# A change to a kernel

A Trainium2 kernel in raw Bass. Each change is traced through the code before it is run; then its result is given, and at the end why.

## The reference

~~~python
import numpy as np
import jax
import jax.numpy as jnp
def _softmax(x, axis=-1):
    return jax.nn.softmax(x, axis=axis)
def _gelu(x):
    return jax.nn.gelu(x, approximate=True)
def _silu(x):
    return jax.nn.silu(x)
def _sigmoid(x):
    return jax.nn.sigmoid(x)
def _layernorm(x, axis=-1, eps=1e-05):
    m = jnp.mean(x, axis=axis, keepdims=True)
    v = jnp.var(x, axis=axis, keepdims=True)
    return (x - m) / jnp.sqrt(v + eps)
def _scatter_add(tgt, idx, src, axis=0):
    return tgt.at[idx].add(src)
def _segment_sum(src, seg, n):
    return jax.ops.segment_sum(src, seg, n)
kernel_name = 'mk_macaron_d1_jaxref_r8_b718cc'
def setup_inputs(seed: int=0):
    np.random.seed(seed)
    _w = jnp.asarray
    def _L0_attn_setup():
        import jax, jax.numpy as jnp
        import numpy as np
        import math
        D_MODEL = 128
        N_HEADS = 16
        D_HEAD = D_MODEL // N_HEADS
        MAX_SEQ_LEN = 256
        BASE = 10000.0
        def _rope_tables(L):
            pos = jnp.arange(L, dtype=jnp.float32)[:, None]
            freqs = jnp.exp(-math.log(BASE) * jnp.arange(0, D_HEAD, 2, dtype=jnp.float32) / D_HEAD)
            angles = pos * freqs
            return (jnp.sin(angles), jnp.cos(angles))
        def _apply_rope(x, sin, cos):
            s = sin[None, :, None, :]
            c = cos[None, :, None, :]
            x_even, x_odd = (x[..., ::2], x[..., 1::2])
            rot_even = x_even * c - x_odd * s
            rot_odd = x_even * s + x_odd * c
            return jnp.stack([rot_even, rot_odd], axis=-1).reshape(x.shape)
        key = jax.random.key(seed)
        k0, k1, k2, k3, k4 = jax.random.split(key, 5)
        B, L = (2, 256)
        scale = 1.0 / math.sqrt(D_MODEL)
        return {'x': jax.random.normal(k0, (B, L, D_MODEL), dtype=jnp.float32), 'W_q': jax.random.normal(k1, (D_MODEL, D_MODEL), dtype=jnp.float32) * scale, 'W_k': jax.random.normal(k2, (D_MODEL, D_MODEL), dtype=jnp.float32) * scale, 'W_v': jax.random.normal(k3, (D_MODEL, D_MODEL), dtype=jnp.float32) * scale, 'W_o': jax.random.normal(k4, (D_MODEL, D_MODEL), dtype=jnp.float32) * scale}
    _L0_attn_in = _L0_attn_setup()
    def _L0_ffn_setup():
        import jax, jax.numpy as jnp
        import numpy as np
        B, S, H, F, E = (1, 256, 128, 256, 8)
        def _swiglu(x, wg, wu, wd):
            return jax.nn.silu(x @ wg.T) * (x @ wu.T) @ wd.T
        key = jax.random.key(seed)
        ks = jax.random.split(key, 8)
        sc = 1.0 / np.sqrt(H)
        scf = 1.0 / np.sqrt(F)
        return {'hidden_states': jax.random.normal(ks[0], (B, S, H), jnp.float32), 'gate_w': jax.random.normal(ks[1], (E, H), jnp.float32) * sc, 'shared_gate': jax.random.normal(ks[2], (F, H), jnp.float32) * sc, 'shared_up': jax.random.normal(ks[3], (F, H), jnp.float32) * sc, 'shared_down': jax.random.normal(ks[4], (H, F), jnp.float32) * scf, 'r_gate': jax.random.normal(ks[5], (E, F, H), jnp.float32) * sc, 'r_up': jax.random.normal(ks[6], (E, F, H), jnp.float32) * sc, 'r_down': jax.random.normal(ks[7], (E, H, F), jnp.float32) * scf}
    _L0_ffn_in = _L0_ffn_setup()
    _d = {'L0_attn_x': _L0_attn_in['x'], 'L0_attn_W_q': _L0_attn_in['W_q'], 'L0_attn_W_k': _L0_attn_in['W_k'], 'L0_attn_W_v': _L0_attn_in['W_v'], 'L0_attn_W_o': _L0_attn_in['W_o'], 'L0_ffn_gate_w': _L0_ffn_in['gate_w'], 'L0_ffn_shared_gate': _L0_ffn_in['shared_gate'], 'L0_ffn_shared_up': _L0_ffn_in['shared_up'], 'L0_ffn_shared_down': _L0_ffn_in['shared_down'], 'L0_ffn_r_gate': _L0_ffn_in['r_gate'], 'L0_ffn_r_up': _L0_ffn_in['r_up'], 'L0_ffn_r_down': _L0_ffn_in['r_down']}
    _x0 = _d['L0_attn_x']
    _d['L0_attn_x'] = jax.random.normal(jax.random.fold_in(jax.random.key(seed), 1), (8, 256, 128), dtype=_x0.dtype)
    del _x0
    return _d
def reference(L0_attn_x, L0_attn_W_q, L0_attn_W_k, L0_attn_W_v, L0_attn_W_o, L0_ffn_gate_w, L0_ffn_shared_gate, L0_ffn_shared_up, L0_ffn_shared_down, L0_ffn_r_gate, L0_ffn_r_up, L0_ffn_r_down):
    def _L0_attn_ref(x, W_q, W_k, W_v, W_o):
        import jax, jax.numpy as jnp
        import numpy as np
        import math
        D_MODEL = 128
        N_HEADS = 16
        D_HEAD = D_MODEL // N_HEADS
        MAX_SEQ_LEN = 256
        BASE = 10000.0
        def _rope_tables(L):
            pos = jnp.arange(L, dtype=jnp.float32)[:, None]
            freqs = jnp.exp(-math.log(BASE) * jnp.arange(0, D_HEAD, 2, dtype=jnp.float32) / D_HEAD)
            angles = pos * freqs
            return (jnp.sin(angles), jnp.cos(angles))
        def _apply_rope(x, sin, cos):
            s = sin[None, :, None, :]
            c = cos[None, :, None, :]
            x_even, x_odd = (x[..., ::2], x[..., 1::2])
            rot_even = x_even * c - x_odd * s
            rot_odd = x_even * s + x_odd * c
            return jnp.stack([rot_even, rot_odd], axis=-1).reshape(x.shape)
        B, L, _ = x.shape
        sin, cos = _rope_tables(L)
        q = (x @ W_q.T).reshape(B, L, N_HEADS, D_HEAD)
        k = (x @ W_k.T).reshape(B, L, N_HEADS, D_HEAD)
        v = (x @ W_v.T).reshape(B, L, N_HEADS, D_HEAD)
        q = _apply_rope(q, sin, cos)
        k = _apply_rope(k, sin, cos)
        scores = jnp.einsum('blhd,bshd->bhls', q, k) / math.sqrt(D_HEAD)
        weights = jax.nn.softmax(scores, axis=-1)
        out = jnp.einsum('bhls,bshd->blhd', weights, v).reshape(B, L, D_MODEL)
        return out @ W_o.T
    def _L0_ffn_ref(hidden_states, gate_w, shared_gate, shared_up, shared_down, r_gate, r_up, r_down):
        import jax, jax.numpy as jnp
        import numpy as np
        B, S, H, F, E = (1, 256, 128, 256, 8)
        def _swiglu(x, wg, wu, wd):
            return jax.nn.silu(x @ wg.T) * (x @ wu.T) @ wd.T
        b, s, h = hidden_states.shape
        x = hidden_states.reshape(-1, h)
        shared_out = _swiglu(x, shared_gate, shared_up, shared_down)
        logits = x @ gate_w.T
        top_id = jnp.argmax(logits, axis=-1)
        score = jax.nn.sigmoid(jnp.max(logits, axis=-1))
        xs = x * score[:, None]
        def body(acc, ws):
            wg, wu, wd, e = ws
            xe = jnp.where((top_id == e)[:, None], xs, 0.0)
            return (acc + _swiglu(xe, wg, wu, wd), None)
        acc0 = jnp.zeros_like(x)
        routed_out, _ = jax.lax.scan(body, acc0, (r_gate, r_up, r_down, jnp.arange(E)))
        return (shared_out + routed_out).reshape(b, s, h)
    x = L0_attn_x
    x = x + 0.5 * _L0_ffn_ref(_layernorm(x, axis=-1), L0_ffn_gate_w, L0_ffn_shared_gate, L0_ffn_shared_up, L0_ffn_shared_down, L0_ffn_r_gate, L0_ffn_r_up, L0_ffn_r_down)
    x = x + _L0_attn_ref(_layernorm(x, axis=-1), L0_attn_W_q, L0_attn_W_k, L0_attn_W_v, L0_attn_W_o)
    x = x + 0.5 * _L0_ffn_ref(_layernorm(x, axis=-1), L0_ffn_gate_w, L0_ffn_shared_gate, L0_ffn_shared_up, L0_ffn_shared_down, L0_ffn_r_gate, L0_ffn_r_up, L0_ffn_r_down)
    return x
_drawn_inputs = setup_inputs
def setup_inputs(seed=0):
    import zlib
    import numpy as np
    out = dict(_drawn_inputs(seed))
    spreads = {}
    factors = {}
    for name, (base, spread) in spreads.items():
        noise = np.random.default_rng([zlib.crc32(name.encode()), seed]).standard_normal(out[name].shape)
        drawn = base * np.exp(spread * noise) if base else spread * noise
        out[name] = jnp.asarray(drawn.astype(out[name].dtype))
    for name, factor in factors.items():
        out[name] = (out[name] * factor).astype(out[name].dtype)
    return out
~~~

## The kernel

This version passes the check below. Parts that the changes do not touch are left out, as marked.

~~~python
from contextlib import ExitStack
import concourse.bass as bass
from concourse import mybir
from concourse.alu_op_type import AluOpType as ALU
import numpy as np
ACT = mybir.ActivationFunctionType
AX = mybir.AxisListType
F32 = mybir.dt.float32
BF16 = mybir.dt.bfloat16
I32 = mybir.dt.int32
U32 = mybir.dt.uint32
P = 128
D = 128
B, L = 8, 256
H, DH = 16, 8
F = 256
E = 8
N = B * L
TILES = N // P
CHUNK = 4
CHUNKS = TILES // CHUNK
# ... lines 22 to 29 stand in the diff
PIECES = [(0, 2), (2, 4), (4, 8), (8, 12), (12, 14), (14, TILES)]
LOAD_OF = [k for k, (j0, j1) in enumerate(LOADS) for j in range(j0, j1)]
ROW = D + 1
EPS = 1e-5
KROWS = 64
MCOL = 6 * DH
QUADS = H // 4
def build(nc, x_in, wqkv_in, wo_in, wgate_in, shgu_in, shdn_in, rgu_in, rdn_in, tab_in, tabb_in, out):
    ctx = ExitStack()
    with ctx:
        def sb(name, shape, dt):
            return ctx.enter_context(nc.sbuf_tensor(name, shape, dt))
        def sem(name):
            return ctx.enter_context(nc.semaphore(name))
        def sems(name, n):
            return [sem(f"{name}{i}") for i in range(n)]
        x = sb("x", [P, TILES, D], F32)
        wqkv = sb("wqkv", [D, 3 * D], F32)
# ... lines 48 to 50 left out
        shdn = sb("shdn", [P, 2, D], F32)
# ... lines 52 to 65 left out
        tile_row = tab[:, o:o + SLOT_TILES]
        o += SLOT_TILES
# ... lines 68 to 97 left out
        ended = sb("ended", [1, SLOT_TILES, 3 * E], F32)
        expertf = sb("expertf", [1, SLOT_TILES], F32)
        expert = sb("expert", [1, SLOT_TILES], I32)
        xs = sb("xs", [P, TILES, ROW], F32)
        sgate = sb("sgate", [P, 2, 512], F32)
        sh = sb("sh", [P, 2, 2, 512], F32)
        xg = sb("xg", [P, SLOT_TILES, ROW], F32)
        spare = sb("spare", [P, SLOT_TILES], I32)
# ... lines 106 to 109 left out
        ys = sb("ys", [P, SLOT_TILES, D], F32)
        yg = xs[:, :, 0:D]
        xs_dram = nc.dram_tensor("xs_sorted", (SLOT_TILES * P, ROW), F32, kind="Internal").ap()
        xs_slots = xs_dram.rearrange("(j p) d -> p j d", p=P)
        y_dram = nc.dram_tensor("y_by_token", (N + SLOT_TILES * P, D), F32, kind="Internal").ap()
        stats2 = sb("stats2", [P, 2, 6], F32)
        meanvar2 = sb("meanvar2", [P, 2, 2, 2], F32)
        rstd2 = sb("rstd2", [P, 2, 2], F32)
        xn2 = sb("xn2", [P, 2, 2, D], F32)
        xnT2 = sb("xnT2", [D, 2, L], F32)
        rc = sb("rc", [P, 2, 2 * D], F32)
        rs = sb("rs", [P, 2, 2 * D], F32)
        rot = sb("rot", [P, 2, 2 * D], F32)
        rem = sb("rem", [P, 2, 2 * D], F32)
        parts = [sb(f"parts{u}", [P, 2, 2, H, KROWS], BF16) for u in range(2)]
        qT = [sb(f"qT{u}", [P, H // 2, L], BF16) for u in range(2)]
        kT = [sb(f"kT{u}", [P, H // 2, 2, L], BF16) for u in range(2)]
        vstage = sb("vstage", [P, 2, 2, D], F32)
        vx = [sb(f"vx{u}", [P, 2, H, 32], F32) for u in range(2)]
        negmax = sb("negmax", [P, 2, 2, H], F32)
        mrem = sb("mrem", [P, 2, H // 2], F32)
        probs = sb("probs", [P, 8, 2 * L], F32)
        pvs = sb("pvs", [P, 2, L], F32)
        rden = sb("rden", [P, 16, 2], F32)
        oatt = sb("oatt", [P, 2, D], F32)
# ... lines 135 to 141 stand in the diff
        def logits_of(n, b):
            s = STEP[n][b]
            return logits_bank[n][b][:, 0:(s.stop - s.start) * E]
        def turned_bank(n, c):
            return bank[2 * n + c % 2]
        x_loaded = sems("x_loaded", CHUNKS)
        gate_loaded = sem("gate_loaded")
        tab_loaded, shw_loaded, rw_loaded, aw_loaded = (sem(n) for n in ("tab_loaded", "shw_loaded", "rw_loaded", "aw_loaded"))
        consts_set, slots_set, slots_cleared = sem("consts_set"), sem("slots_set"), sem("slots_cleared")
        ln_stats, ln_rstd, xn_ready = sem("ln_stats"), sem("ln_rstd"), sem("xn_ready")
        xT_filled, xT_copied = sem("xT_filled"), sem("xT_copied")
        lg_filled = sem("lg_filled")
        top_ready, tanh_ready, score_ready, onehot_ready = (sem(n) for n in ("top_ready", "tanh_ready", "score_ready", "onehot_ready"))
        rank_filled, slot_ready = sem("rank_filled"), sem("slot_ready")
        xs_ready, scattered = sems("xs_ready", 2), sems("scattered", 2)
        expert_ready = sem("expert_ready")
        sg_filled, su_filled, ssilu, sh_ready, sy_filled, sy_added = (sem(n) for n in ("sg_filled", "su_filled", "ssilu", "sh_ready", "sy_filled", "sy_added"))
        xg_loaded = sems("xg_loaded", len(LOADS))
        gT_filled, gT_copied, gu_filled, rsilu, rh_ready = (sem(n) for n in ("gT_filled", "gT_copied", "gu_filled", "rsilu", "rh_ready"))
        hT_filled, hT_copied, ry_filled, ys_ready = (sem(n) for n in ("hT_filled", "hT_copied", "ry_filled", "ys_ready"))
        y_scattered, y_loaded = sems("y_scattered", 2), sems("y_loaded", len(PIECES))
        ffn_added, out_stored = sem("ffn_added"), sem("out_stored")
        dve_step, pool_step = sem("dve_step"), sem("pool_step")
        uses = ["qa", "ka", "qkv0", "qkv1", "back", "mb", "qb", "kb", "oT", "wo", "ma", "xT"]
        lag = dict(qa=1, ka=1, qkv0=2, qkv1=2, back=-1, mb=0, qb=1, kb=1, oT=-1, wo=-1, ma=1, xT=3)
        filled = {n: sem("filled_" + n) for n in uses}
        emptied = {n: sem("emptied_" + n) for n in uses}
        a_stats, a_rstd, a_xn = sem("a_stats"), sem("a_rstd"), sem("a_xn")
        roped, rotated, part1, rem_ready, part2, part3, vx_ready = (sem(n) for n in ("roped", "rotated", "part1", "rem_ready", "part2", "part3", "vx_ready"))
        s_filled, s_reduced, m_split = sem("s_filled"), sem("s_reduced"), sem("m_split")
# ... lines 172 to 178 stand in the diff
            def note(self, ins):
                ins.then_inc(self.s, 1)
                self.n += 1
            def link(self, ins):
                ins.then_inc(self.s, 1)
                self.n += 1
                self.eng.wait_ge(self.s, self.n)
        HH = H // 2
        AHEAD = 4
        class Turn:
            def __init__(self, i):
                self.i, self.u, self.v = i, i % 2, 1 - i % 2
                has = lambda k: 0 <= i + k < B
                self.e, self.m, self.pr, self.nx, self.nx2, self.f = (has(k) for k in (0, 1, 2, 3, 4, -1))
            def unit(self, n):
                k = n + H - HH + AHEAD
                b, half, k = (self.i + k // H, k % H // HH, k % HH)
                return (b, half, k) if 0 <= b < B else None
# ... lines 197 to 201 left out
        def attention(turn, i0=-2):
            for i in range(i0, B + 1):
                turn(Turn(i))
        def routed(turn):
            for j in range(-1, SLOT_TILES + 1):
                turn(j, j % 2, lambda d, j=j: 0 <= j + d < SLOT_TILES)
        block = ctx.enter_context(nc.Block())
        @block.sync
        def _(sp):
            xv = x_in.rearrange("p (c i d) -> c p i d", i=CHUNK, d=D)
            sp.dma_start(x[:, 0:CHUNK, :], xv[0]).then_inc(x_loaded[0], 16)
            sp.dma_start(x[:, CHUNK:2 * CHUNK, :], xv[1]).then_inc(x_loaded[1], 16)
            sp.dma_start(tab[:], tab_in).then_inc(tab_loaded, 16)
            sp.dma_start(tabb[:], tabb_in).then_inc(tab_loaded, 16)
            sp.dma_start(wgate[:], wgate_in).then_inc(gate_loaded, 16)
            for c in range(2, CHUNKS):
                sp.dma_start(x[:, c * CHUNK:(c + 1) * CHUNK, :], xv[c]).then_inc(x_loaded[c], 16)
# ... lines 219 to 225 stand in the diff
            sp.dma_start(wo[:], wo_in).then_inc(aw_loaded, 16)
            for n in range(2):
                for k, (j0, j1) in enumerate(LOADS):
                    if k == 0:
                        sp.wait_ge(scattered[0], 16 * sum(FIRST[:n + 1]))
                    if j0 == (0, SURE)[n]:
                        sp.wait_ge(scattered[1], 16 * sum(TILES - f for f in FIRST[:n + 1]))
                    sp.dma_start(xg[:, j0:j1, :], xs_slots[:, j0:j1, :]).then_inc(xg_loaded[k], 16)
                if n == 0:
                    for k in range(len(LOADS)):
                        sp.wait_ge(xg_loaded[k], 16)
                    sp.dma_start(xs_slots[:, :, D:ROW].bitcast(I32), spare[:].unsqueeze(2), allow_slow_non_contiguous=True).then_inc(slots_cleared, 16)
                yv = y_dram[0:N, :].rearrange("(p i) d -> p i d", i=TILES)
                for k, (i0, i1) in enumerate(PIECES):
                    if i0 == 0:
                        sp.wait_ge(y_scattered[0], 16 * sum(HOME[:n + 1]))
                    if i0 == FIRST[n]:
                        sp.wait_ge(y_scattered[1], 16 * sum(SLOT_TILES - h for h in HOME[:n + 1]))
                    sp.dma_start(yg[:, i0:i1, :], yv[:, i0:i1, :]).then_inc(y_loaded[k], 16)
            ov = out.rearrange("p (i d) -> p i d", d=D)
            for i0, i1 in PIECES:
                sp.wait_ge(ffn_added, TILES + i1)
                sp.dma_start(ov[:, i0:i1, :], x[:, i0:i1, :]).then_inc(out_stored, 16)
            sp.wait_ge(out_stored, 16 * len(PIECES))
        @block.gpsimd
        def _(pool):
            g = nc.gpsimd
            st = Steps(pool, pool_step)
            g.memset(neghalf[:], -0.5).then_inc(consts_set, 1)
            pool.wait_ge(consts_set, 1)
# ... lines 256 to 259 left out
                g.tensor_tensor(rstd[:, s], rstd[:, s], neghalf[:, s], ALU.pow).then_inc(ln_rstd, 1)
            def scatter(n, b, tiles):
                pool.wait_ge(slot_ready, 2 * n + b + 1)
                pool.wait_ge(slots_cleared, 16 * (n + 1))
                first = STEP[n][b].start
                done = sum(STEP[m][b].stop - STEP[m][b].start for m in range(n))
                for i in tiles:
                    pool.wait_ge(xs_ready[b], done + i - first + 1)
                    g.indirect_dma_start(
                        xs_dram, bass.IndirectOffsetOnAxis(ap=slot[:, i:i + 1], axis=0), xs[:, i, :], None,
                        bounds_check=SLOT_TILES * P - 1, oob_is_err=False).then_inc(scattered[b], 16)
            def scatter_results(n):
                for j in range(SLOT_TILES):
                    pool.wait_ge(xg_loaded[LOAD_OF[j]], 16 * (n + 1))
                    pool.wait_ge(ys_ready, n * SLOT_TILES + j + 1)
                    g.indirect_dma_start(
                        y_dram, bass.IndirectOffsetOnAxis(ap=xg[:, j, D:ROW].bitcast(U32), axis=0), ys[:, j, :], None,
                        bounds_check=N + SLOT_TILES * P - 1, oob_is_err=False).then_inc(y_scattered[int(j >= HOME[n])], 16)
# ... lines 278 to 284 stand in the diff
            scatter(0, 1, range(FIRST[0], TILES))
            pool.wait_ge(fills_set, 4)
            for u in range(2):
                v5 = vx[u][:].rearrange("p t (f s g) c -> p (t f) s g c", f=2, s=2)
                for s_ in range(2):
                    g.memset(v5[:, :, s_, :, 16 + s_:17 + s_], 1.0).then_inc(consts_set, 1)
                g.memset(parts[u][:, :, 1, :, MCOL:MCOL + 3], 1.0).then_inc(consts_set, 1)
            def turn(T, piece=None):
                i, u, v = T.i, T.u, T.v
                def split_max(b, half):
                    w, h0 = b % 2, half * HH
                    if b == 0:
                        pool.wait_ge(m_split, 1)
                    pool.wait_ge(s_reduced, H * b + HH * half + HH)
                    m = negmax[:, w, :, h0:h0 + HH]
                    mc = [parts[w][:, :, 0, h0:h0 + HH, MCOL + k] for k in range(3)]
                    st.link(g.tensor_copy(mc[0], m))
                    st.link(g.tensor_tensor(mrem[:], m, mc[0], ALU.subtract))
# ... lines 303 to 307 left out
                def rotate(t):
                    pool.wait_ge(roped, 2 * (i + 2) + t + 1)
                    g.tensor_tensor(rot[:, t, :], rc[:, t, :], rs[:, t, :], ALU.add).then_inc(rotated, 1)
# ... lines 311 to 378 left out
            scatter(1, 0, range(BEFORE_RSTD))
            ffn_rstd(1, CHUNKS - 1)
            scatter(1, 0, range(BEFORE_RSTD, FIRST[1]))
# ... lines 382 to 384 left out
        def _(act):
# ... lines 386 to 396 left out
            def ffn(n):
                def silu(c):
# ... lines 399 to 401 left out
                    for k in range(2):
                        ins = a.activation(sgate[:, k, :], gate_bank[k][:], ACT.Silu)
# ... lines 404 to 426 left out
                r = n * SLOT_TILES
# ... lines 428 to 448 left out
            def attention_turn(T, piece=None):
# ... lines 450 to 455 left out
                def copy_keys(half, k):
# ... lines 457 to 459 left out
                    ins = a.copy(kT[v][64 * k:64 * k + 64, 4 * half:4 * half + 4, k, :], src[64 * k:64 * k + 64])
                    if k:
                        ins.then_inc(emptied[name], 1)
                    elif i == -1 and half == 0:
                        ins.then_inc(keys_half, 1)
# ... lines 465 to 520 left out
            act.wait_ge(consts_set, 1)
# ... lines 522 to 532 left out
        def _(dve):
            v_ = nc.vector
            st = Steps(dve, dve_step)
            def normalise(o_, x_, mv, r_):
                return v_.tensor_scalar(o_, x_, mv, r_, ALU.subtract, ALU.mult)
# ... lines 538 to 556 left out
            def choose(n, b):
# ... lines 558 to 566 left out
                st.link(v_.tensor_tensor(is_top[:, s, :], is_top[:, s, :], em8, ALU.mult))
# ... lines 568 to 570 left out
            def weigh(n, b):
                s = STEP[n][b]
                dve.wait_ge(tanh_ready, 2 * n + b + 1)
                v_.tensor_scalar(score[:, s], tanh_half[:, s], 0.5, 0.5, ALU.mult, ALU.add).then_inc(score_ready, 1)
            def place_pages(n, b):
# ... lines 576 to 579 left out
                if b == 0:
                    count = ranks[:, FIRST[n], :].unsqueeze(1).unsqueeze(3).to_broadcast([P, 2, E, 16])
                    st.link(v_.tensor_tensor(over[:], count, limits.unsqueeze(2).to_broadcast([P, 2, E, 16]), ALU.is_ge))
                    st.link(v_.tensor_reduce(pages[:, 1:3, :], over[:], AX.X, ALU.add))
                    st.note(v_.tensor_tensor(moved[:, 0, :, E:2 * E], pages_to_start[:, :, E:2 * E], by_e(pages[:, 1, :], E), ALU.mult))
                    st.link(v_.tensor_tensor(moved[:, 1], pages_to_start, by_e(flat(pages[:, 1:3, :]), 2 * E), ALU.mult))
                    st.link(v_.tensor_reduce(starts[:, 1:3, :], moved[:], AX.X, ALU.add))
                    st.note(v_.scalar_tensor_tensor(out=limit[:, 1:3, :], in0=pages[:, 1:3, :], scalar=float(P), in1=starts[:, 1:3, :], op0=ALU.mult, op1=ALU.add))
                else:
                    count = ranks[:, TILES, :].unsqueeze(2).to_broadcast([P, E, 16])
                    st.link(v_.tensor_tensor(over[:, 0], count, limits[:, 1, :].unsqueeze(1).to_broadcast([P, E, 16]), ALU.is_ge))
                    st.link(v_.tensor_reduce(pages[:, 3, :], over[:, 0], AX.X, ALU.add))
                    st.link(v_.tensor_tensor(moved[:, 1], pages_to_start, by_e(flat(pages[:, 2:4, :]), 2 * E), ALU.mult))
                    st.link(v_.tensor_reduce(starts[:, 3, :], moved[:, 1], AX.X, ALU.add))
                    st.note(v_.scalar_tensor_tensor(out=limit[:, 3, :], in0=pages[:, 3, :], scalar=float(P), in1=starts[:, 3, :], op0=ALU.mult, op1=ALU.add))
                lo = 1 + b
                st.link(v_.tensor_tensor(further[:], starts[:, lo + 1, :], starts[:, lo, :], ALU.subtract))
            def place_rows(n, b):
# ... lines 598 to 602 left out
                st.link(v_.tensor_tensor(slot8[:, s, :], ranks[:, s, :], by_tile(starts[:, lo, :]), ALU.add))
                st.link(v_.tensor_tensor(past[:, s, :], slot8[:, s, :], by_tile(limit[:, lo, :]), ALU.is_ge))
                st.link(v_.tensor_tensor(past[:, s, :], past[:, s, :], by_tile(further[:]), ALU.mult))
                st.link(v_.tensor_tensor(slot8[:, s, :], slot8[:, s, :], past[:, s, :], ALU.add))
                st.link(v_.tensor_tensor(slot8[:, s, :], slot8[:, s, :], onehot[:, s, :], ALU.mult))
                st.link(v_.tensor_reduce(slotf[:, s], slot8[:, s, :], AX.X, ALU.add))
# ... lines 609 to 612 left out
            def find_experts(n):
                st.link(v_.tensor_tensor(ended[:], flat_limit.unsqueeze(1).to_broadcast([1, SLOT_TILES, 3 * E]),
                                         tile_row[0:1, :].unsqueeze(2).to_broadcast([1, SLOT_TILES, 3 * E]), ALU.is_le))
                st.link(v_.tensor_reduce(expertf[:], ended[:], AX.X, ALU.add))
                st.link(v_.tensor_copy(expert[:], expertf[:]))
                v_.tensor_scalar(expert[:], expert[:], E - 1, None, ALU.bitwise_and).then_inc(expert_ready, 1)
            def make_slots():
                dve.wait_ge(tab_loaded, 32)
                v_.tensor_copy(xg[:, :, D].bitcast(I32), spare_no).then_inc(slots_set, 1)
                v_.tensor_copy(spare[:], spare_no)
                v_.tensor_copy(xs[:, :, D].bitcast(I32), token_no)
            flat_limit = limit[0:1, 1:4, :].rearrange("p s e -> p (s e)")
            def ffn(n):
                def shared_hidden(c):
                    k0 = n * CHUNKS + c
                    dve.wait_ge(ssilu, 2 * k0 + 2)
                    if k0 >= 2:
                        dve.wait_ge(sy_filled, k0 - 1)
                    for k in range(2):
                        dve.wait_ge(su_filled, 2 * k0 + k + 1)
                        ins = v_.tensor_tensor(sh[:, c % 2, k, :], sgate[:, k, :], up_bank[k][:], ALU.mult)
                    ins.then_inc(sh_ready, 1)
                def shared_add(c):
# ... lines 636 to 642 stand in the diff
                    make_slots()
                    moments(n, 2)
                    normalise_chunk(n, 1)
                    moments(n, 3)
                    choose(n, 0)
                    normalise_chunk(n, 2)
                    weigh(n, 0)
                    normalise_chunk(n, 3)
                    place(n, 0)
                    choose(n, 1)
                    weigh(n, 1)
                    place(n, 1)
                    shared_hidden(0)
                    shared_hidden(1)
                    shared_add(0)
                else:
                    moments(n, CHUNKS - 1)
                    shared_hidden(0)
                    normalise_chunk(n, CHUNKS - 1)
                    shared_hidden(1)
                    shared_add(0)
                    choose(n, 1)
                    weigh(n, 1)
                    place_pages(n, 1)
# ... lines 667 to 674 stand in the diff
                r = n * SLOT_TILES
                def turn(j, u, has):
                    if has(1):
                        dve.wait_ge(rsilu, r + j + 2)
                        if r + j >= 1:
                            dve.wait_ge(hT_filled, r + j)
                        v_.tensor_tensor(rh[:, 1 - u, :], rsg[:, 1 - u, :], gu_bank[1 - u][:, F:2 * F], ALU.mult).then_inc(rh_ready, 1)
                    if has(-1):
                        dve.wait_ge(ry_filled, r + j)
                        v_.tensor_copy(ys[:, j - 1, :], ry_bank[:, 0:D]).then_inc(ys_ready, 1)
                    if n == 0:
                        beside_routed(j)
                routed(turn)
                if n:
                    for k in range(len(PIECES)):
                        add_experts(n, k)
            def add_experts(n, k):
                i0, i1 = PIECES[k]
                if i0 == 0:
                    dve.wait_ge(sy_added, CHUNKS * (n + 1))
                dve.wait_ge(y_loaded[k], 16 * (n + 1))
                v_.scalar_tensor_tensor(out=x[:, i0:i1, :], in0=yg[:, i0:i1, :], scalar=0.5, in1=x[:, i0:i1, :],
                                        op0=ALU.mult, op1=ALU.add).then_inc(ffn_added, i1 - i0)
            def turn(T, piece=None):
# ... lines 699 to 711 left out
                def rope(t):
# ... lines 713 to 721 left out
                    v_.tensor_tensor(heads(rc[:, t, :]), heads(qk), cos[:, t, :].unsqueeze(1).to_broadcast([P, 2 * H, DH]), ALU.mult)
                    for odd in range(2):
                        ins = v_.tensor_tensor(pairs(rs[:, t, :])[:, :, :, odd], pairs(qk)[:, :, :, 1 - odd],
                                               sn[:, :, odd].unsqueeze(1).to_broadcast([P, 2 * H, DH // 2]), ALU.mult)
# ... lines 726 to 739 left out
                def divide():
# ... lines 741 to 746 left out
                    for k in range(2):
                        ins = v_.tensor_tensor(ov[:, :, k], bk[:, :, :, k * DH:(k + 1) * DH],
                                               rv[:, :, :, k].unsqueeze(3).to_broadcast([P, 4, 4, DH]), ALU.mult)
# ... lines 750 to 755 left out
                def add_attention():
                    dve.wait_ge(filled["wo"], i)
                    v_.tensor_tensor(tile(2 * (i - 1), 2), work[uses.index("wo") % 2][:, 0:L], tile(2 * (i - 1), 2), ALU.add).then_inc(emptied["wo"], 1)
# ... lines 759 to 772 left out
                def rotate(t):
                    dve.wait_ge(roped, t + 1)
                    v_.tensor_tensor(rot[:, t, :], rc[:, t, :], rs[:, t, :], ALU.add).then_inc(rotated, 1)
# ... lines 776 to 810 left out
                def copy_keys():
                    dve.wait_ge(filled["ka"], 1)
                    src = work[uses.index("ka") % 2][:].bitcast(BF16).rearrange("p (r s) -> p r s", r=4)
                    v_.tensor_copy(kT[0][64:128, 0:4, 1, :], src[64:128]).then_inc(emptied["ka"], 1)
# ... lines 815 to 878 left out
                if j == 17:
                    turn(Turn(-3), "normalise")
                if j == 18:
                    turn(Turn(-3), "turned")
                    turn(Turn(-2), "normalise")
                if j == 20:
                    turn(Turn(-2), "rotate 0")
                if j == 21:
                    turn(Turn(-2), "rotate 1")
            v_.memset(zero[:], 0.0).then_inc(zero_set, 1)
            st.note(v_.memset(moved[:, 0, :, 0:E], 0.0))
            st.link(v_.memset(xg[:], 0.0))
            moments(0, 0)
            ffn(0)
            attention(turn)
            ffn(1)
        @block.tensor
        def _(pe):
# ... lines 897 to 902 stand in the diff
                    pe.wait_ge(xT_copied, n * CHUNKS + c - 1)
                for i in range(CHUNK):
                    ins = t_.transpose(turned_bank(n, c)[:, i * P:(i + 1) * P], xn[:, c * CHUNK + i, :], ident)
                ins.then_inc(xT_filled, 1)
            def logits(n, c):
                if n == 0 and c == 0:
                    pe.wait_ge(gate_loaded, 16)
                pe.wait_ge(xT_copied, n * CHUNKS + c + 1)
                b = int(c * CHUNK >= FIRST[n])
                for i in range(c * CHUNK, (c + 1) * CHUNK):
                    at = (i - STEP[n][b].start) * E
                    ins = mm(logits_of(n, b)[:, at:at + E], xnT[:, i * P:(i + 1) * P], wgate[:])
                if (c + 1) * CHUNK == STEP[n][b].stop:
                    ins.then_inc(lg_filled, 1)
            def count(n, b):
                pe.wait_ge(onehot_ready, 2 * n + b + 1)
                if b:
                    pe.wait_ge(slot_ready, 2 * n + 1)
                oh = onehotb[:]
                s = STEP[n][b]
                mm(rank[:, s.start * E:s.stop * E], upper, oh[:, s, :].rearrange("p i e -> p (i e)"), start=(b == 0), stop=False, skip_group_check=True)
                for i in range(s.start, s.stop):
                    w = TILES - i
                    ins = mm(rank[:, (i + 1) * E:].rearrange("p (i e) -> p i e", e=E), onesb,
                             oh[:, i:i + 1, :].to_broadcast([P, w, E]), start=False, stop=(i == s.stop - 1), skip_group_check=True)
                ins.then_inc(rank_filled, 1)
            def shared_gate(n, c, halves=range(2)):
                k0 = n * CHUNKS + c
                if k0:
                    pe.wait_ge(ssilu, 2 * k0)
                for k in halves:
                    ins = mm(gate_bank[k][:], shgu[:, k * P:(k + 1) * P], xnT[:, c * 512:(c + 1) * 512])
                if k:
                    ins.then_inc(sg_filled, 1)
            def shared_up(n, c):
                k0 = n * CHUNKS + c
                if k0:
                    pe.wait_ge(sh_ready, k0)
                for k in range(2):
                    mm(up_bank[k][:], shgu[:, F + k * P:F + (k + 1) * P], xnT[:, c * 512:(c + 1) * 512]).then_inc(su_filled, 1)
# ... lines 943 to 953 stand in the diff
                r = n * SLOT_TILES
                def turn_g(j):
                    if j < 2 or LOAD_OF[j] != LOAD_OF[j - 1]:
                        pe.wait_ge(xg_loaded[LOAD_OF[j]], 16 * (n + 1))
                    if r + j >= 2:
                        pe.wait_ge(gT_copied, r + j - 1)
                    t_.transpose(gT_bank[j % 2][:, 0:P], xg[:, j, 0:D], ident).then_inc(gT_filled, 1)
# ... lines 961 to 971 stand in the diff
                    pe.wait_ge(shw_loaded, 32)
                    shared_gate(n, 0, [0])
                    count(n, 1)
                    shared_gate(n, 0, [1])
                    shared_up(n, 0)
                    shared_gate(n, 1)
                    shared_up(n, 1)
                    shared_down(n, 0)
                    shared_gate(n, 2)
                else:
                    pe.wait_ge(emptied["wo"], B)
                    shared_gate(n, 1)
                    shared_up(n, 1)
                    turn_chunk(n, CHUNKS - 1)
                    shared_down(n, 0)
                    logits(n, CHUNKS - 1)
                    shared_gate(n, 2)
                    count(n, 1)
                shared_up(n, 2)
# ... lines 991 to 1004 stand in the diff
                def turn(j, u, has):
                    if has(1):
                        pe.wait_ge(gT_copied, r + j + 2)
                        if r + j >= 1:
                            pe.wait_ge(rh_ready, r + j)
                        mm(gu_bank[1 - u][:], xgT[:, 1 - u, :], rgu[:, bass.ds(experts[j + 1] * (2 * F), 2 * F)]).then_inc(gu_filled, 1)
                    if has(3):
                        turn_g(j + 3)
                    if has(0):
                        pe.wait_ge(rh_ready, r + j + 1)
                        if r + j >= 1:
                            pe.wait_ge(hT_copied, r + j)
                        for k in range(2):
                            ins = t_.transpose(hT_bank[:, k * P:(k + 1) * P], rh[:, u, k * P:(k + 1) * P], ident)
                        ins.then_inc(hT_filled, 1)
                    if has(-1):
                        v = 1 - u
# ... lines 1022 to 1024 left out
                        for k in range(2):
                            ins = mm(ry_bank[:, 0:D], rhT[:, v, k, :], rdn[:, bass.ds(experts[j - 1] * (2 * D) + k * D, D)], start=(k == 0), stop=(k == 1))
                        ins.then_inc(ry_filled, 1)
                    if n == 0 and j == 18:
                        pe.wait_ge(sy_added, CHUNKS)
# ... lines 1030 to 1039 left out
            def attention_turn(T, piece=None):
                i, u, v = T.i, T.u, T.v
                def work_bank(name):
# ... lines 1043 to 1049 left out
                    if i == -1:
                        before_, seq = {"qa": ("qkv0", 0), "ka": ("xT", 1), "qb": ("qa", 0), "kb": ("ka", 0)}[name]
                        pe.wait_ge(emptied[before_], seq + 1)
                        if before_ == "ka":
                            pe.wait_ge(keys_half, 1)
# ... lines 1055 to 1063 left out
                def turn_parts(name):
# ... lines 1065 to 1067 left out
                    for pair in range(4):
                        for t in range(2):
                            h = h0 + 2 * pair
                            at = (2 * pair + t) * P
                            ins = t_.transpose(to[:, at:at + P], parts[w][:, t, q, h:h + 2, :].rearrange("p a c -> p (a c)"), identb)
                    ins.then_inc(filled[name], 1)
                def scores(b, half, k):
                    w, h0, at = b % 2, half * HH // 2, H * b + HH * half + k
                    if k == 0:
                        for name in (("qa", "ka"), ("qb", "kb"))[half]:
                            pe.wait_ge(emptied[name], b + 1)
                        if b == 0 and half == 0:
                            pe.wait_ge(keys_half, 1)
# ... lines 1081 to 1083 left out
                    mm(sbank[k % 2][:], qT[w][:, h0 + pair, t * P:(t + 1) * P],
                       kT[w][:, h0 + pair, :, :].rearrange("p a s -> p (a s)")).then_inc(s_filled, 1)
                def scores_t(h):
# ... lines 1087 to 1092 left out
                    for k in range(2):
                        ins = mm(stbank[st_bank(i, h)][:, k * L:(k + 1) * L], kT[u][:, h // 2, h % 2, k * P:(k + 1) * P], qT[u][:, h // 2, :])
                    ins.then_inc(st_filled, 1)
                def values(b, k):
# ... lines 1097 to 1102 left out
                    for c in range(2):
                        for g in range(4):
                            h = 4 * k + g
                            ins = mm(pvbank[32 * g:32 * g + 32, f_ * L:(f_ + 1) * L], vx[b % 2][:, c, h, :],
                                     probs[:, h % 8, c * L:(c + 1) * L], start=(s2 == 0 and c == 0), stop=(s2 == 1 and c == 1))
                    ins.then_inc(pv_done, 1)
                def project(t):
# ... lines 1110 to 1112 left out
                    mm(w[:, 0:3 * D], xnT2[:, u, t * P:(t + 1) * P], wqkv[:]).then_inc(filled[f"qkv{t}"], 1)
                def turn_back():
                    w = work_bank("back")
                    pe.wait_ge(pv_copied, i)
                    for c in range(4):
                        ins = t_.transpose(w[:, c * P:(c + 1) * P], pvs[:, c % 2, (c // 2) * P:(c // 2 + 1) * P], ident)
                    ins.then_inc(filled["back"], 1)
                def turn_out():
                    w = work_bank("oT")
                    pe.wait_ge(emptied["back"], i)
                    for t in range(2):
                        ins = t_.transpose(w[:, t * P:(t + 1) * P], oatt[:, t, :], ident)
                    ins.then_inc(filled["oT"], 1)
                def project_out():
                    w = work_bank("wo")
                    pe.wait_ge(emptied["oT"], i)
                    for t in range(2):
                        ins = mm(w[:, t * P:(t + 1) * P], oT[:, t * P:(t + 1) * P], wo[:])
                    ins.then_inc(filled["wo"], 1)
                def turn_normalised():
                    w = work_bank("xT")
                    pe.wait_ge(a_xn, 2 * (i + 3) + 2)
                    for t in range(2):
                        ins = t_.transpose(w[:, t * P:(t + 1) * P], xn2[:, v, t, :], ident)
# ... lines 1137 to 1149 left out
                for n in range(H):
# ... lines 1151 to 1162 left out
                    if i == B - 1 and n == 14:
                        count(1, 0)
# ... lines 1165 to 1188 left out
                        turn_parts("mb")
                    if n == 6 and T.e:
                        values(i, 0)
                    if n == (5 if i == -1 else 7) and T.m:
                        turn_parts("qb")
                    if n == (5 if i == -1 else 8) and T.m:
                        turn_parts("kb")
                    if n == 9 and T.f:
                        turn_out()
                    if n == 10 and T.e:
                        values(i, 1)
                    if n == 12 and T.f:
                        project_out()
                    if n == (11 if i == -1 else 14) and T.m:
                        pe.wait_ge(m_split, 2 * (i + 1) + 1)
                        turn_parts("ma")
                    if n == 14 and T.nx and i >= 0:
                        turn_normalised()
# ... lines 1207 to 1212 stand in the diff
            attention(attention_turn)
            ffn(1)
TAB_COLS = P + 4 * DH + 4 * E + 2 * E * E + E + SLOT_TILES + TILES + SLOT_TILES
TABB_COLS = 3 * P
def tables():
    f = np.float32
    freqs = np.exp((-np.log(10000.0)).astype(f) * np.arange(0, DH, 2, dtype=f) / f(DH)).astype(f)
    angle = (np.arange(L, dtype=f)[:, None] * freqs).astype(f)
    by_tile = lambda a: a.reshape(2, P, DH).transpose(1, 0, 2).reshape(P, 2 * DH)
    cos = by_tile(np.repeat(np.cos(angle), 2, axis=1))
    sin = by_tile(np.stack([-np.sin(angle), np.sin(angle)], axis=-1))
    row = lambda a: np.tile(np.asarray(a, f).reshape(1, -1), (P, 1))
    ones = np.ones((E, E))
    tab = np.concatenate([np.eye(P, dtype=f), cos, sin, row([np.arange(1, 17) * P, np.arange(16) * P + 1]),
                          row(P * np.concatenate([np.triu(ones, 1), np.tril(ones, -1)], axis=1)), row(np.arange(E) - E),
                          row(np.arange(SLOT_TILES) * P), np.arange(N, dtype=f).reshape(P, TILES), N + np.arange(SLOT_TILES * P, dtype=f).reshape(-1, P).T], axis=1)
    tabb = np.concatenate([np.eye(P), np.triu(np.ones((P, P)), 1), np.ones((P, P))], axis=1)
    return np.ascontiguousarray(tab, f), tabb
def kernel(L0_attn_x, L0_attn_W_q, L0_attn_W_k, L0_attn_W_v, L0_attn_W_o, L0_ffn_gate_w, L0_ffn_shared_gate,
# ... lines 1232 to 1238 left out
    arrays = {
# ... lines 1240 to 1244 left out
        "shdn": np.transpose(np.reshape(np.transpose(L0_ffn_shared_down), (2, P, D)), (1, 0, 2)),
# ... lines 1246 to 1257 left out
~~~

## The check

Each version is built for the chip and then run in the instruction-level simulator with its race detector on. The run must end, and the outputs must be finite and agree with the reference within bounds. A version can fail by a data race, a semaphore race, a deadlock, NaN or inf, wrong values, a read of memory that it has not written, or a refusal by the build. The simulator fills memory that was never written with NaN and refuses most reads of bytes that still belong to an earlier tile. The race detector takes semaphore waits and drains, with what follows from them, as order. Queue order serves between TensorE's matmuls and transposes, except in the row-tile case below; on another engine it does not order a compute instruction's write after an earlier compute instruction's read, whatever the distance. It also counts as data races, when nothing orders them, two engines on one PSUM bank and 32-partition quadrant, reads included; two matmuls from different row tiles of one tiling mode into one bank and quadrant; and two Pool instructions in which different Q7 cores both read or both write the same 16 partitions, the cores being counted from each operand's start partition. A wait on an engine's compute instruction covers its earlier compute instructions. Most reads of SBUF or PSUM bytes last written under another tensor's name are refused, padding included.

## Change 1, to the kernel above

~~~diff
--- before.py
+++ after.py
@@ -22,8 +22,9 @@
 SLOT_TILES = TILES + E - 1
 FIRST = (4, 12)
 STEP = [(slice(0, f), slice(f, TILES)) for f in FIRST]
-BEFORE_RSTD = 3
+BEFORE_RSTD = 4
 HELD = 4
+IDLE_PRODUCTS = 16
 SURE = FIRST[1] - (E - 1)
 LOADS = [(0, 2), (2, SURE), (SURE, 8), (8, 12), (12, 16), (16, 20), (20, SLOT_TILES)]
 HOME = [f + E - 1 for f in FIRST]
@@ -135,7 +136,7 @@
         oT = sb("oT", [D, L], F32)
         bank = [ctx.enter_context(nc.psum_tensor(f"bank{i}", [P, 512], F32)) for i in range(8)]
         work, sbank, stbank, pvbank = bank[0:2], bank[2:4], bank[4:7], bank[7]
-        gate_bank, up_bank, down_bank, rank_bank = bank[4:6], bank[6:8], bank[1], bank[2]
+        gate_bank, up_bank, down_bank, rank_bank = bank[4:6], bank[6:8], (bank[1], bank[0]), bank[2]
         gT_bank, gu_bank, hT_bank, ry_bank = bank[4:6], bank[6:8], bank[3], bank[2]
         logits_bank = ((bank[3], bank[7]), (bank[3], bank[0]))
         rank = rank_bank[:, 0:(TILES + 1) * E]
@@ -172,7 +173,7 @@
         st_filled, exp_done, pv_done, pv_copied = sem("st_filled"), sem("exp_done"), sem("pv_done"), sem("pv_copied")
         o_ready = sem("o_ready")
         zero_set, fills_set = sem("zero_set"), sem("fills_set")
-        keys_half = sem("keys_half")
+        keys_half, keys_cleared = sem("keys_half"), sem("keys_cleared")
         class Steps:
             def __init__(self, eng, s):
                 self.eng, self.s, self.n = eng, s, 0
@@ -219,7 +220,7 @@
             sp.dma_start(shgu[:], shgu_in).then_inc(shw_loaded, 16)
             sp.dma_start(shdn[:], shdn_in).then_inc(shw_loaded, 16)
             sp.wait_ge(slots_set, 1)
-            sp.dma_start(xs_slots, xg[:]).then_inc(slots_cleared, 16)
+            sp.dma_start(xs_dram.rearrange("(p j) d -> p j d", j=SLOT_TILES), xg[:]).then_inc(slots_cleared, 16)
             sp.dma_start(rgu[:], rgu_in).then_inc(rw_loaded, 16)
             sp.dma_start(rdn[:], rdn_in).then_inc(rw_loaded, 16)
             sp.dma_start(wqkv[:], wqkv_in).then_inc(aw_loaded, 16)
@@ -278,7 +279,7 @@
                     if n == 0:
                         beside_routed(j)
             for u in range(2):
-                g.memset(kT[u][:].bitcast(F32), 0.0).then_inc(consts_set, 1)
+                g.memset(kT[u][:].bitcast(F32), 0.0).then_inc(keys_cleared, 1)
             for c in range(CHUNKS):
                 ffn_rstd(0, c)
             scatter(0, 0, range(FIRST[0]))
@@ -636,7 +637,7 @@
                     dve.wait_ge(sy_filled, n * CHUNKS + c + 1)
                     s = slice(c * CHUNK, (c + 1) * CHUNK)
                     xc = x[:, s, :].rearrange("p i d -> p (i d)")
-                    v_.scalar_tensor_tensor(out=xc, in0=down_bank[:], scalar=0.5, in1=xc, op0=ALU.mult, op1=ALU.add).then_inc(sy_added, 1)
+                    v_.scalar_tensor_tensor(out=xc, in0=down_bank[c % 2][:], scalar=0.5, in1=xc, op0=ALU.mult, op1=ALU.add).then_inc(sy_added, 1)
                 if n == 0:
                     moments(n, 1)
                     normalise_chunk(n, 0)
@@ -667,8 +668,8 @@
                 shared_hidden(2)
                 if n:
                     place_rows(n, 1)
+                find_experts(n)
                 shared_add(1)
-                find_experts(n)
                 shared_hidden(3)
                 shared_add(2)
                 shared_add(3)
@@ -897,6 +898,10 @@
             t_ = nc.tensor
             def mm(o_, l, r, start=True, stop=True, **k):
                 return t_.matmul(o_, l, r, start=start, stop=stop, **k)
+            def idle_products(count):
+                zeros = kT[0][:, 0, :, :].rearrange("p a s -> p (a s)")
+                for k in range(count):
+                    mm(bank[6][:], zeros[:, 0:P], zeros)
             def turn_chunk(n, c):
                 pe.wait_ge(xn_ready, (n * CHUNKS + c + 1) * CHUNK)
                 if c >= 2:
@@ -943,11 +948,11 @@
             def shared_down(n, c):
                 k0 = n * CHUNKS + c
                 pe.wait_ge(sh_ready, k0 + 1)
-                if k0:
-                    pe.wait_ge(sy_added, k0)
+                if c >= 2:
+                    pe.wait_ge(sy_added, k0 - 1)
                 for i in range(CHUNK):
                     for k in range(2):
-                        ins = mm(down_bank[:, i * P:(i + 1) * P], sh[:, c % 2, k, i * P:(i + 1) * P], shdn[:, k, :],
+                        ins = mm(down_bank[c % 2][:, i * P:(i + 1) * P], sh[:, c % 2, k, i * P:(i + 1) * P], shdn[:, k, :],
                                  start=(k == 0), stop=(k == 1))
                 ins.then_inc(sy_filled, 1)
             def ffn(n):
@@ -961,11 +966,15 @@
                 if n == 0:
                     pe.wait_ge(tab_loaded, 32)
                     turn_chunk(n, 0)
+                    idle_products(3)
                     logits(n, 0)
                     turn_chunk(n, 1)
+                    idle_products(3)
                     logits(n, 1)
                     count(n, 0)
+                    idle_products(1)
                     turn_chunk(n, 2)
+                    idle_products(2)
                     turn_chunk(n, 3)
                     logits(n, 2)
                     logits(n, 3)
@@ -991,14 +1000,14 @@
                 shared_down(n, 1)
                 shared_gate(n, 3)
                 shared_up(n, 3)
+                pe.wait_ge(expert_ready, n + 1)
+                pe.load(expert_regs, expert[0:1, :])
+                experts = [t_.snap(r_, min_val=0, max_val=E - 1) for r_ in expert_regs]
                 shared_down(n, 2)
                 if n:
                     pe.wait_ge(ssilu, 2 * CHUNKS * (n + 1))
                     turn_g(0)
                     turn_g(1)
-                pe.wait_ge(expert_ready, n + 1)
-                pe.load(expert_regs, expert[0:1, :])
-                experts = [t_.snap(r_, min_val=0, max_val=E - 1) for r_ in expert_regs]
                 shared_down(n, 3)
                 if n == 0:
                     pe.wait_ge(rw_loaded, 32)
@@ -1207,6 +1216,8 @@
                     if n == 15 and T.e:
                         values(i, 2)
             expert_regs = [pe.alloc_register(f"expert{k}") for k in range(SLOT_TILES)]
+            pe.wait_ge(keys_cleared, 1)
+            idle_products(IDLE_PRODUCTS)
             ffn(0)
             for s_ in (gT_copied, rh_ready, hT_copied, ys_ready):
                 pe.wait_ge(s_, SLOT_TILES)
~~~

### Trace

1. Hunks in order.
- Constants: `BEFORE_RSTD` goes from 3 to 4, and `IDLE_PRODUCTS = 16` is added.
- `down_bank` becomes the pair `(bank[1], bank[0])`.
- New semaphore `keys_cleared`.
- SP: the initial fill of `xs_dram` uses view `(p j) d` instead of `(j p) d`.
- Pool: the two `kT` memsets increment `keys_cleared` instead of `consts_set`.
- DVE: `shared_add` reads `down_bank[c % 2]`; `find_experts` moves ahead of `shared_add(1)`.
- PE: `idle_products` writes `bank[6]` from `kT[0]`; `shared_down` alternates banks and waits `sy_added >= k0 - 1` only for `c >= 2`; the `expert` load moves ahead of `shared_down(n, 2)`; idle calls are added at the start and in `ffn(0)`.

2. `BEFORE_RSTD = 4`. Pool runs `scatter(1, 0, range(4))`, then `ffn_rstd(1, 3)`, then tiles 4 to 11. Tile 3 waits `xs_ready[0] >= 4 + 3 - 0 + 1 = 8`, `slot_ready >= 3` and `slots_cleared >= 32`. Could tile 3 of `xs` need the rstd of chunk 3? Tile 3 belongs to chunk 0, and step b=0 covers tiles 0 to 11, whose placement does not need chunk 3. Tiles 0 to 2 already had the same slot and clear waits before that rstd. The producer of `xs_ready` is left out. A cycle would need it to place tile 3 behind work following `normalise_chunk(1, 3)`; no printed line does so.

3. Bank 0 as a down bank, n=0. Earlier use: `turned_bank(0, c)` is bank 0 for c=0 and 2. `logits(0, 3)` waits `xT_copied >= 4`, so all copies out are done, and PE issues it before any `shared_down`. `logits_bank[0]` is banks 3 and 7. Bank 0 is free at `shared_down(0, 1)`.

4. Reuse inside n=0. c=0 (bank 1) and c=1 (bank 0) have no `sy_added` wait. c=2 (bank 1) waits `sy_added >= 1`, the read of c=0. c=3 (bank 0) waits `>= 2`, the read of c=1. DVE adds in order 0, 1, 2, 3, so the counts name the right reads. While DVE reads one bank PE writes the other.

5. n=1. c=0 has k0=4 and no wait. Bank 1 was last `wo` (`uses.index("wo")` is 9, odd), and PE waits `emptied["wo"] >= B` first. The n=0 additions were covered by `pe.wait_ge(sy_added, CHUNKS)` at j=18. c=1 writes bank 0, which is also `logits_bank[1][1]`: `logits(1, 3)` fills it for tiles 12 to 15. Is the DVE read finished? PE issues `count(n, 1)` before `shared_down(n, 1)`, and it waits `onehot_ready >= 4`. The one-hot is derived from those logits, so that wait follows the read. The attention's last even-index use, `oT`, is closed by `pe.wait_ge(emptied["oT"], i)` in `project_out`. c=2 waits 5 and c=3 waits 6, matching the additions of n=1's c=0 and c=1.

6. What else did the dropped `sy_added` waits protect? `sh[:, c % 2]` reuse is held by `sy_filled >= k0 - 1` on DVE. Banks 6 and 7 become `gu_bank`: `shared_down(n, 3)` waits `sh_ready >= k0 + 1`, after DVE's last read of `up_bank`. Banks 4 and 5 become `gT_bank`: for n=1 the wait `ssilu >= 16` stands before `turn_g`. For n=0 the routed part follows `sh_ready >= 4`, and DVE waited for `ssilu >= 8` before that increment. Attention pieces need banks 0 and 1 from n=0; their first use, `xT` (index 11, bank 1), belongs to the work after the j=18 wait, which asks for all four additions. Part of that PE code is left out.

7. `expert` reorder and a possible cycle, n=0. DVE: `shared_hidden(2)`, `find_experts`, `shared_add(1)`, `shared_hidden(3)`. PE: `shared_up(2)`, `shared_down(1)`, `shared_gate(3)`, `shared_up(3)`, wait `expert_ready >= 1`, `shared_down(2)`. `shared_hidden(2)` needs `ssilu >= 6`, `sy_filled >= 1`, `su_filled >= 6`, all issued before the PE wait. `shared_up(3)` needs `sh_ready >= 3`, which is `shared_hidden(2)`. `find_experts` needs only `limit`, from `place`, and `tile_row` of `tab`, which DVE has already waited for in `make_slots`. No cycle. For n=1, `place_rows(1, 1)` precedes `find_experts`, and its count is ahead of `shared_up(2)` on PE. Rewriting `expert` for n=1 follows n=0's load through many PE increments on which DVE waits. The registers are reloaded after every n=0 routed product in PE program order, and snapped anew.

8. Initial fill. Row `23p + j` now receives `xg[p, j, :]`: 128 × 23 = 2944 rows, all written once, 23 × 129 × 4 = 11868 contiguous bytes per partition. The last column holds `N + 128j + p`. Must the spare number match its row? It is only the destination of an unused slot's result in `y_dram`; a permutation keeps all 2944 values distinct and below `N + SLOT_TILES * P`. The Trainium skill's DMA page asks for unique scatter indices within one DMA, and this keeps them unique, across slots also. The second clear writes `spare` through `xs_slots`, overwriting that column everywhere. Data columns were all zero, so they are unaffected. Scatters still wait `slots_cleared`.

9. `idle_products`. `kT[0][:, 0, :, :]` flattens to [128, 512] bf16; stationary [128, 128]; output [128, 512] fp32 is 2 KiB, one bank, as the skill's PSUM page requires. Who writes the source first? Pool's memset for u=0, awaited by `pe.wait_ge(keys_cleared, 1)`. The u=1 increment comes from the same engine later, so value 1 denotes the first memset. The memsets stand early on Pool with no printed wait on PE. Later key writes read `filled[...]` products, so they follow the idle reads.

10. Bank 6 during idling: before `shared_up(0, 0)` no printed engine reads it; turned banks are 0 and 1, logits 3 and 7, rank 2. Consecutive PE writes have queue order with full-array operands. `rank` accumulates in bank 2, so a `start=True` in bank 6 does not clear its bits.

11. `consts_set` now totals 1 + 6 = 7 instead of 9. Does a wait ask for 8 or 9? The printed waits are `pool.wait_ge(consts_set, 1)` and `act.wait_ge(consts_set, 1)`, both met by `neghalf`. Waits in the left-out lines cannot be seen. Did a consts wait order the `kT` clear before key copies? `ffn_rstd` follows the memsets on Pool, and normalisation, transposes and key copies descend from `ln_rstd`; a wait on an engine's compute instruction covers its earlier compute instructions.

12. No fault follows from the printed lines. The riskiest new access is n=1's `shared_down` into bank 0 over live logits, closed by `pe.wait_ge(onehot_ready, 2 * n + b + 1)`. What remains open is an unseen `consts_set` count or `xs` order, either of which would give a hang. The forecast is a pass.

Verdict before the run: it passes the check (chance of passing: 82 in 100).

### Result

The version passed the check.

## Why change 1 passed

A near version gave wrong values:

~~~text
output 0 (8, 256, 128): relative error 9.521e-02 (under 2e-2 is asked for); farthest at (3, 53, 37): 1.0460093021392822 for 2.558119773864746
~~~

From that version to this one:

~~~diff
--- before.py
+++ after.py
@@ -23,5 +23,5 @@
 FIRST = (4, 12)
 STEP = [(slice(0, f), slice(f, TILES)) for f in FIRST]
-BEFORE_RSTD = 3
+BEFORE_RSTD = 4
 HELD = 4
 IDLE_PRODUCTS = 16
@@ -667,7 +667,7 @@
                     place_pages(n, 1)
                 shared_hidden(2)
-                find_experts(n)
                 if n:
                     place_rows(n, 1)
+                find_experts(n)
                 shared_add(1)
                 shared_hidden(3)
@@ -902,5 +902,5 @@
                 zeros = kT[0][:, 0, :, :].rearrange("p a s -> p (a s)")
                 for k in range(count):
-                    mm(bank[7][:], zeros[:, 0:P], zeros)
+                    mm(bank[6][:], zeros[:, 0:P], zeros)
             def turn_chunk(n, c):
                 pe.wait_ge(xn_ready, (n * CHUNKS + c + 1) * CHUNK)
~~~

The tightest place is the scratch bank of `idle_products`. `logits_bank` gives pass 0, step 1 `bank[7]`, and `logits(0, 1)` fills it for tiles 4 to 7 (columns 0 to 31). `idle_products(1)` and `idle_products(2)` come later, while `choose(0, 1)` reads only after `logits(0, 3)` has incremented `lg_filled`. `mm(bank[6][:], zeros[:, 0:P], zeros)` keeps those logits intact: bank 6 is first needed by `shared_up(0, 0)`, later on the same PE queue.

The near version wrote `mm(bank[7][:], ...)`. With the default `start=True`, a product of zeros overwrites all 512 columns, so tiles 4 to 7 reach `choose` with zero logits: wrong expert and wrong score. `logits(0, 2)` and `logits(0, 3)` then write tiles 8 to 15 correctly. All these writes share the PE queue and the reader waits for `lg_filled`, so nothing races and nothing is NaN.

The message agrees: the farthest error is in batch 3, which `tile(2 * (i - 1), 2)` maps to tiles 6 and 7. That the other two differing places are harmless alone was not run. The deciding rule, that a `start=True` product overwrites the elements it writes (here all 512 columns of the bank), comes from the skill's PSUM page; the overlap comes from the code.

On a chip. No chip run of this version is shown, and a pass in the simulator leaves that open.

The trace in hindsight. The forecast was right. Step 10 decided it: it lists turned banks 0 and 1, logits banks 3 and 7 and rank bank 2, leaving bank 6 free until `shared_up(0, 0)`. Step 12 named bank 0 in pass 1 as the riskiest access; that is also closed, but the near version broke at the idle products' bank. Steps 2, 6 and 11 rested partly on left-out lines: the producer of `xs_ready`, part of the attention code on PE, and any further wait on `consts_set`. The pass settles that none of these hangs or races in the simulator.

To carry over. When dummy matmuls are added to keep TensorE busy, list for each call which banks hold results written earlier and not yet read, including logits that are filled over several chunks before their single increment.
